# A change to a kernel

A Trainium2 kernel in raw Bass. Each change is traced through the code before it is run; then its result is given, and at the end why.

## The kernel

This version passes the check below. Parts that the changes do not touch are left out, as marked.

~~~python
import concourse.bass as bass
from concourse import mybir
from contextlib import ExitStack
def conv_attn_ssm_moe(nc, x, xT, dw1, pw1, b1, dw2, pw2, b2, gamma, w_zdt, w_xbc, conv_w, conv_b,
                      dt_bias, a_log, d_skip, gnorm_w, norm_w, w_outT, routerT, w1T, w3T, w2T, out):
    fp32, bf16, f32r = mybir.dt.float32, mybir.dt.bfloat16, mybir.dt.float32r
    ALU, ACT, AX = mybir.AluOpType, mybir.ActivationFunctionType, mybir.AxisListType
    P = 128
    TILES = x.shape[0] // P
    NT = 8
    SEQ = NT * P
    C = x.shape[1]
    H, HD, NS = 8, 32, 32
    DI = H * HD
    TAPS = 4
    LAG = 5
    ATANH = [1.0, 0.33333157962211934, 0.20012429465084794, 0.1398064909942622, 0.14087686162896493]
    E, TOP = 8, 2
    HID = w1T.shape[2]
    HC = [(P * k, min(P, HID - P * k)) for k in range(-(-HID // P))]
    TOKENS = TILES * P
    REGION = TOKENS + P
    SLOTS = TOP * TILES + E
    ROW = C + 2
    GROUP = 4
    DIGITS = GROUP + 2
    PAD = TOP * TOKENS
    LN_EPS, RMS_EPS, FLT_EPS = 1e-5, 1e-5, 1.1920928955078125e-07
    ctx = ExitStack()
    with ctx:
        def sb(name, shape, dt=fp32):
            return ctx.enter_context(nc.sbuf_tensor(name, shape, dt))
        def ps(name, shape, dt=fp32):
            return ctx.enter_context(nc.psum_tensor(name, shape, dt))
        def sem(name):
            return ctx.enter_context(nc.semaphore(name))
# ... lines 37 to 52 left out
        XT, X = sb("XT", [P, SEQ]), sb("X", [P, NT, C])
        QH, QL = sb("QH", [P, SEQ], f32r), sb("QL", [P, SEQ], f32r)
        V = sb("V", [P, NT, C])
        PR, PT = sb("PR", [P, SEQ]), sb("PT", [P, SEQ])
        NM, RS, RG = sb("NM", [P, NT]), sb("RS", [P, NT]), sb("RG", [P, NT])
        TA = sb("TA", [P, NT, C])
        BN = sb("BN", [P, NT, 6])
        MV = sb("MV", [P, NT, 2])
        st = sb("st", [P, 7, 4])
        XN = sb("XN", [P, 2, C])
        TR = sb("TR", [P, NT, C])
        XNT = sb("XNT", [P, 2 * P])
        XBC = sb("XBC", [P, 3, TAPS - 1 + SEQ])
        CV, TH = sb("CV", [P, 3, 2 * P]), sb("TH", [P, 3, 2 * P])
        SX = sb("SX", [P, 2, 3, 2 * P])
        CTP = sb("CTP", [P, 2, 2 * P])
        TZ = sb("TZ", [P, 2, DI])
        SZ = sb("SZ", [P, 2, 2, DI])
        dts = sb("dts", [P, 10, 2, H])
        DT = sb("DT", [P, 2, 2, H])
        AD = sb("AD", [P, 64])
        CT = sb("CT", [P, P])
        ECUM, ETOT, DEC = (sb(n, [P, 2, 2, H]) for n in ("ECUM", "ETOT", "DEC"))
# ... lines 76 to 79 left out
        XDT = sb("XDT", [P, 2, DI + HD])
        XW, YO, Y2 = (sb(n, [P, DI]) for n in ("XW", "YO", "Y2"))
        YG = sb("YG", [P, DI])
        BNAT, GT = sb("BNAT", [P, P]), sb("GT", [P, P])
        ED, M = sb("ED", [P, H, P]), sb("M", [P, H, P])
        ST, STE = sb("ST", [P, DI]), sb("STE", [P, DI])
        SQ, SS = sb("SQ", [P, DI]), sb("SS", [P, 1])
        RY = sb("RY", [P, 2, 2])
        YT = sb("YT", [P, 2, P])
        T2 = sb("T2", [P, TILES, C])
        BN2, MV2 = sb("BN2", [P, NT, 6]), sb("MV2", [P, NT, 2])
        rs2 = sb("rs2", [P, 3, NT])
        XA = sb("XA", [P, TOP, NT, ROW])
        VT = sb("VT", [P, 4 * P])
        rT = sb("rT", [P, 64])
        LG, PB, OHS, SA, PM = (sb(n, [P, NT, E]) for n in ("LG", "PB", "OHS", "SA", "PM"))
        OH = sb("OH", [P, TOP, NT, E])
        M8 = sb("M8", [P, NT, 8])
        IX = sb("IX", [P, NT, 8], mybir.dt.uint32)
        IXF = sb("IXF", [P, NT, TOP])
        r8 = sb("r8", [P, 6, NT])
        PCT = sb("PCT", [P, 2, NT, E])
        OFF = sb("OFF", [P, NT + 1, E])
        iota8, ebase = sb("iota8", [P, E]), sb("ebase", [P, E])
        TOK = sb("TOK", [P, NT])
        SLF = sb("SLF", [P, TOP, NT])
        SL = sb("SL", [P, TOP, NT], mybir.dt.uint32)
        ZT = sb("ZT", [P, 2 * E, ROW])
        ZI = sb("ZI", [P, E], mybir.dt.uint32)
        pidx = sb("pidx", [P, 1])
        NTE, CTE = sb("NTE", [P, E]), sb("CTE", [P, E])
        NTI = sb("NTI", [P, E], mybir.dt.int32)
        itile = sb("itile", [P, SLOTS])
        GE = SX[:].rearrange("p a m t -> p (a m t)")[:, 0:SLOTS * E].rearrange("p (t e) -> p t e", e=E)
        TB = sb("TB", [P, 3, SLOTS])
        EXPERT = sb("EXPERT", [P, SLOTS + DIGITS])
        DIGS = sb("DIGS", [P, SLOTS + 1])
        TBI = sb("TBI", [P, 2, SLOTS + 1], mybir.dt.int32)
        W1, W3 = sb("W1", [P, E * HID]), sb("W3", [P, E * HID])
        W2 = sb("W2", [P, E, len(HC), C])
        GX = sb("GX", [P, GROUP, ROW])
        GXT = TA[:, 0:2, :]
        SH = XT[:, 0:2 * HID].rearrange("p (a h) -> p a h", a=2)
        HH = X[:].rearrange("p t c -> p (t c)")[:, 0:2 * HID].rearrange("p (a h) -> p a h", a=2)
        HT = V[:].rearrange("p t c -> p (t c)")[:, 0:2 * len(HC) * P].rearrange("p (a k t) -> p a k t", a=2, t=P)
        YE = sb("YE", [P, GROUP, C])
        DIX = sb("DIX", [P, GROUP, 1], mybir.dt.uint32)
        GATE = sb("GATE", [P, GROUP, 1])
        xg = nc.dram_tensor("rows_by_expert", [E * REGION + E * P, ROW], fp32, kind="Internal").ap()
        yg = nc.dram_tensor("results_by_choice", [PAD + 2 * E * P, C], fp32, kind="Internal").ap()
        pX, pY = ps("pX", [P, 2 * 512]), ps("pY", [P, 2 * 512])
        pa, pb, pc, pd = (ps(n, [P, 512]) for n in ("pa", "pb", "pc", "pd"))
        S = {}
        wide = lambda a, k: a[:, k * SEQ:(k + 1) * SEQ]
        heads = lambda a: a[:].rearrange("p h t -> p (h t)")
        Y01 = [[PR[:], PT[:]], [heads(ED), heads(M)], [wide(W1, 0), wide(W1, 1)], [wide(W3, 0), wide(W3, 1)]]
        Y01 = [[a.rearrange("p (t c) -> p t c", c=C) for a in two] for two in Y01]
        def s(name):
            if name not in S:
                S[name] = sem(name)
            return S[name]
        def upto(eng, name, base, c):
            if not isinstance(base, int):
                eng.wait_ge(s(name), base + c)
            elif base + c > 0:
                eng.wait_ge(s(name), min(base + c, TILES))
        def apart(eng):
            eng.sem_inc(s("apart"), 1)
        class Steps:
            def __init__(self, eng, name, base, c, tiles, per_tile):
                self.eng, self.sem, self.n = eng, s(name), 0
                self.start, self.total = base * per_tile + c * per_tile, tiles * per_tile
            def then(self, ins, last=False):
                self.n += 1
                assert self.n < self.total
                if last:
                    ins.then_inc(self.sem, self.total - self.n + 1)
                    self.n = self.total
                else:
                    ins.then_inc(self.sem, 1)
                self.eng.wait_ge(self.sem, self.start + self.n)
        def there(base, c):
            return not isinstance(base, int) or 0 <= base + c < TILES
        block = ctx.enter_context(nc.Block())
        def batches(eng, step):
            for i in range(2 * NT):
                step(i // NT * NT, i % NT)
            with eng.Fori(2 * NT, TILES - 2 * NT + 1, NT) as base:
                for i in range(NT):
                    step(base, i)
            for i in range(3 * NT - 1):
                step(TILES - NT + i // NT * NT, i % NT)
        NLOAD = 2 + 3 + 2 + 3 + 3 + 2 + 1 + 1
        @block.sync
        def _(sp):
            def load(dst, src):
                sp.dma_start(dst, src).then_inc(s("loaded"), 16)
            row = lambda v, n: v.rearrange("(a n) -> a n", a=1).broadcast_to([P, n])
            sp.dma_start(XT[:], xT[0:P, :]).then_inc(s("xT_loaded"), 16)
            xtok = x.rearrange("(t p) c -> p t c", p=P)
            for h in range(2):
                half = slice(h * NT // 2, (h + 1) * NT // 2)
                sp.dma_start(X[:, half, :], xtok[:, half, :]).then_inc(s(f"x{h}_loaded"), 16)
            col = lambda v: v.rearrange("(p a) -> p a", a=1)
            load(pcol[:, 3:4], col(norm_w))
            load(pcol[:, 4:5], row(gamma, 1))
            load(b2b[:], row(b2, C))
            load(wz[:], w_zdt)
            load(wx[:, 0:DI + 2 * NS], w_xbc)
            sp.wait_ge(s("zeroed"), 1)
            load(cw[:, 0:2, :], conv_w[0:2 * P, :].rearrange("(m p) k -> p m k", p=P))
            load(cw[0:2 * NS, 2, :], conv_w[2 * P:, :])
            for m in range(3):
                part = conv_b[m * P:min((m + 1) * P, DI + 2 * NS)]
                load(cb[0:part.shape[0], m:m + 1], col(part))
            for k, v in enumerate((dt_bias, a_log, d_skip)):
                load(hrow[:, k, :], row(v, H))
            for m in range(2):
                load(gw[:, m:m + 1], col(gnorm_w[m * P:m * P + P]))
            load(wo[:], w_outT.rearrange("(k p) c -> p k c", p=P))
            load(rT[:, 0:E], routerT)
            def load_expert(dst, src):
                sp.dma_start(dst, src).then_inc(s("experts_loaded"), 16)
            load_expert(W1[:].rearrange("p (e h) -> p e h", e=E), w1T.rearrange("e c h -> c e h"))
            load_expert(W3[:].rearrange("p (e h) -> p e h", e=E), w3T.rearrange("e c h -> c e h"))
            for k, (h0, hn) in enumerate(HC):
                load_expert(W2[0:hn, :, k, :], w2T[:, h0:h0 + hn, :].rearrange("e h c -> h e c"))
            def step(base):
                upto(sp, "t_ready", base, NT // 2)
                sp.dma_start(X[:, 0:NT // 2, :], xtok[:, bass.ds(base + NT, NT // 2), :]).then_inc(s("x0_loaded"), 16)
                upto(sp, "projected", base, NT)
                sp.dma_start(XT[:], xT[bass.ds(base * 16 + P, P), :]).then_inc(s("xT_loaded"), 16)
                upto(sp, "t_ready", base, NT)
                sp.dma_start(X[:, NT // 2:, :], xtok[:, bass.ds(base + NT + NT // 2, NT // 2), :]).then_inc(s("x1_loaded"), 16)
            step(0)
            with sp.Fori(NT, TILES - 2 * NT + 1, NT) as base:
                step(base)
            sp.wait_ge(s("zt_ready"), 2)
            sp.dma_start(xg[E * REGION:, :].rearrange("(t p) c -> p t c", p=P), ZT[:, E:, :]).then_inc(s("filled_up"), 16)
            sp.wait_ge(s("zi_ready"), 1)
            for x_ in range(E):
                row = sp.value_load(ZI[0:1, x_:x_ + 1], min_val=x_ * REGION, max_val=x_ * REGION + TOKENS)
                sp.dma_start(xg[bass.ds(row, P), :], ZT[:, x_, :]).then_inc(s("filled_up"), 16)
            sp.wait_ge(s("table_ready"), 1)
            for c_ in range(TOP):
                sp.wait_ge(s(f"scattered{c_}"), 16 * TILES)
            sp.wait_ge(s("filled_up"), 16 * (E + 1))
            def fetch(t, j):
                row = sp.value_load(TBI[0:1, 0, bass.ds(t + j, 1)], min_val=0, max_val=E * REGION + (E - 1) * P)
                if not (isinstance(t, int) and t == 0):
                    sp.wait_ge(s("gxt_ps"), t + j + 1 - GROUP)
                    sp.wait_ge(s("dix_ready"), t + j + 1 - GROUP)
                sp.dma_start(GX[:, j, :], xg[bass.ds(row, P), :]).then_inc(s(f"gx{j}_loaded"), 16)
            for j in range(GROUP):
                fetch(0, j)
            with sp.Fori(GROUP, SLOTS - GROUP + 1, GROUP) as t:
                for j in range(GROUP):
                    fetch(t, j)
            for j in range(GROUP):
                sp.wait_ge(s(f"ye{j}_scattered"), 16 // GROUP * SLOTS)
            def y_load(b):
                for c_ in range(TOP):
                    src = yg[bass.ds(b * NT * P + c_ * TOKENS, NT * P), :].rearrange("(t p) c -> p t c", p=P)
                    sp.dma_start(Y01[b % len(Y01)][c_], src).then_inc(s(f"y{b % len(Y01)}_loaded"), 16)
            for b in range(TILES // NT):
                if b >= len(Y01):
                    sp.wait_ge(s("added"), b + 1 - len(Y01))
                y_load(b)
        @block.tensor
        def _(pe):
            mm = nc.tensor.matmul
            def project_q():
                for h in range(2):
                    last = mm(pX[:, 512 * h:512 * h + 512], pw1s[:], XT[:, 512 * h:512 * h + 512], start=True, stop=True)
                last.then_inc(s("qps"), NT)
            def project_v():
                for j in range(NT):
                    last = mm(pX[:, P * j:P * j + P], XT[:, P * j:P * j + P], pw2s[:], start=True, stop=True)
                last.then_inc(s("projected"), NT)
            def rows_of_x(base, grp):
                upto(pe, "xa_ready", base, 4 * grp - 4)
                upto(pe, "st_ready", base, 2)
                upto(pe, "yo_ready", base, 2)
                if grp:
                    upto(pe, "lg_ready", base, -4)
                for j in range(4):
                    last = nc.tensor.transpose(pd[:, P * j:P * j + P], XA[:, 0, 4 * grp + j, 0:C], ident[:])
                last.then_inc(s("vT_ps"), 4)
            def logits(base, grp):
                upto(pe, "vT_ready", base, 4 * grp - 4)
                for j in range(4):
                    last = mm(pd[:, 64 * j:64 * j + 64], VT[:, P * j:P * j + P], rT[:], start=True, stop=True, skip_group_check=True)
                last.then_inc(s("logits_ps"), 4)
            def step(base, i):
# ... lines 274 to 345 left out
                if there(base, e):
# ... lines 347 to 354 left out
                    last.then_inc(s("yT_ps"), 1)
                if isinstance(base, int) and base == 0 and i == 3:
                    pe.wait_ge(s("setup"), 1)
                if front_a:
# ... lines 359 to 384 left out
                if i == NT - 1 and there(base, NT):
                    if isinstance(base, int):
                        pe.wait_ge(s("xT_loaded"), 16 * (base // NT + 2))
                    else:
                        pe.wait_ge(s("xT_loaded"), base * 2 + 32)
                    upto(pe, "exp_ready", base, NT)
# ... lines 391 to 432 left out
            def x_T(t, j):
                j, t = j % GROUP, t + j // GROUP * GROUP
                pe.wait_ge(s(f"gx{j}_loaded"), t * 4 + 16)
                nc.tensor.transpose(pa[:, 0:P], GX[:, j, 0:C], ident[:]).then_inc(s("gxt_ps"), 1)
            def experts_of(t):
                packed = pe.value_load(TBI[0:1, 1, bass.ds(t, 1)], min_val=0, max_val=E ** DIGITS - 1)
                return [packed // E ** j % E for j in range(DIGITS)]
            def hidden(n, par, expert, between):
                pe.wait_ge(s("gxt_ready"), n)
                cols = bass.ds(expert * HID, HID)
                mm(pX[:, 512 * par:512 * par + HID], GXT[:, par, :], W1[:, cols], start=True, stop=True).then_inc(s("h1_ps"), 1)
                between()
                mm(pY[:, 512 * par:512 * par + HID], GXT[:, par, :], W3[:, cols], start=True, stop=True).then_inc(s("h3_ps"), 1)
            def hidden_T(n, par):
                pe.wait_ge(s("hh_ready"), n)
                if not (isinstance(n, int) and n == 1):
                    pe.wait_ge(s("hT_ready"), n - 1)
                for k, (h0, hn) in enumerate(HC):
                    last = nc.tensor.transpose(pc[0:hn, P * k:P * k + P], HH[:, par, h0:h0 + hn], ident[:])
                last.then_inc(s("hT_ps"), 1)
            def result(n, par, expert):
                pe.wait_ge(s("hT_ready"), n)
                if not isinstance(n, int) or n > 2:
                    pe.wait_ge(s("ye_ready"), n - 2)
                for k, (h0, hn) in enumerate(HC):
                    last = mm((pd, pb)[par][:, 0:C], HT[0:hn, par, k, :], W2[0:hn, bass.ds(expert, 1), k, :], start=k == 0, stop=k == len(HC) - 1)
                last.then_inc(s("y_ps"), 1)
            def group(t):
                experts = experts_of(t)
                for j in range(GROUP):
                    def between():
                        if not (isinstance(t, int) and t + j == SLOTS - 1):
                            x_T(t, j + 1)
                        if not (isinstance(t, int) and t + j == 0):
                            hidden_T(t + j, (j - 1) % 2)
                    hidden(t + j + 1, j % 2, experts[2 + j], between)
                    if not (isinstance(t, int) and t + j < 2):
                        result(t + j - 1, j % 2, experts[j])
            x_T(0, 0)
            group(0)
            with pe.Fori(GROUP, SLOTS - 2 * GROUP + 1, GROUP) as t:
                group(t)
            group(SLOTS - GROUP)
# ... lines 476 to 480 left out
        def _(act):
            A = nc.scalar.activation
# ... lines 483 to 485 left out
            def take_q():
                for h in range(2):
                    q = slice(512 * h, 512 * h + 512)
                    last = A(QH[:, q], pX[:, q], ACT.Identity, bias=pcol[:, 2:3])
                last.then_inc(s("qh_ready"), NT)
            def step(base, i):
# ... lines 492 to 496 left out
                if decays:
# ... lines 498 to 500 left out
                    upto(act, "sx_ready", base, k + 2)
                    A(CTP[0:NS, kpar, :], SX[NS:2 * NS, kpar, 2, :], ACT.Copy).then_inc(s("bc_ready"), 2)
                    upto(act, "dec_in", base, k + 2)
                    A(DEC[:, kpar], R1b[:], ACT.Exp).then_inc(s("dec_exp"), 2)
                if there(base, o):
                    upto(act, "pT_ps", base, o + 1)
                    upto(act, "o_ps", base, o)
                    A(PT[:], pY[:], ACT.Copy).then_inc(s("pt_act"), 1)
                if decays:
                    upto(act, "ct3_ps", base, k + 2)
                    A(CT3[0:48, kpar, :], pb[:, :].bitcast(bf16)[0:48, 0:P], ACT.Copy)
                    A(NCT3[0:48, kpar, :], pb[:, :].bitcast(bf16)[0:48, 0:P], ACT.Copy, scale=-1.0).then_inc(s("ct3_ready"), 2)
                if front_a:
                    upto(act, "norm_ready", base, fa + 2)
# ... lines 515 to 523 left out
                    upto(act, "nau_ready", base, fb + 2)
                    A(dts[:, 2], dts[:, 1], ACT.Exp).then_inc(s("enau_ready"), 2)
                if i == 7 and there(base, -NT):
                    rows_of_x(base, 0)
                if there(base, k):
                    upto(act, "xs_ready", base, k + 1)
                    upto(act, "state_ps", base, k)
                    A(BNAT[:], pa[:, 2 * P:3 * P], ACT.Copy).then_inc(s("bnat_ready"), 1)
                    upto(act, "m_ready", base, k)
                    A(GT[:], pa[:, 3 * P:4 * P], ACT.Copy).then_inc(s("gT_ready"), 1)
                if there(base, i):
                    upto(act, "nm_ready", base, i + 1)
                    upto(act, "pT_ps", base, i)
                    upto(act, "rg_ready", base, i - 1)
                    A(PR[:], pX[:], ACT.Exp, bias=NM[:, i:i + 1], accum_out=RS[:, i:i + 1]).then_inc(s("exp_ready"), 1)
                if there(base, e):
                    upto(act, "yg_ready", base, e + 1)
                    upto(act, "sst_ready", base, e)
                    A(SQ[:], YG[:], ACT.Square, accum_out=SS[:]).then_inc(s("ss_ready"), 1)
                    upto(act, "yT_ps", base, e + 1)
                    A(YT[:].rearrange("p a b -> p (a b)"), pb[:, 0:DI], ACT.Copy).then_inc(s("yT_ready"), 1)
                if front_a:
                    upto(act, "xnT_ps", base, fa + 2)
                    A(XNT[:], pc[:, 0:2 * P], ACT.Copy).then_inc(s("xnT_ready"), 2)
                if there(base, k):
                    upto(act, "d_ps", base, k + 1)
                    A(ED[:].rearrange("p h t -> p (h t)"), pY[:], ACT.Exp).then_inc(s("expD_ready"), 1)
                if front_a:
                    for j in range(2):
                        last = A(TR[:, fa % NT + j, :], TA[:, fa % NT + j, :], ACT.Identity, bias=st[:, 5, j:j + 1], scale=st[:, 6, j:j + 1])
                    last.then_inc(s("tr_ready"), 2)
                if i == 7 and there(base, -NT):
                    rows_of_x(base, 1)
                    upto(act, "xa_ready", base, 0)
                    if not (isinstance(base, int) and base == NT):
                        act.wait_ge(s("scattered1"), base * 16 - 16 * NT)
                    A(XA[:, 1, :, 0:C], XA[:, 0, :, 0:C], ACT.Copy).then_inc(s("xa_copied"), NT)
                if i == NT - 1 and there(base, NT):
                    upto(act, "qps", base, 2 * NT)
                    upto(act, "s_ready", base, NT)
                    take_q()
                if front_a:
                    fo = (fa % NT) * P + TAPS - 1
                    upto(act, "xbc01_ps", base, fa + 2)
                    A(XBC[:, 0:2, fo:fo + 256], pc[:].rearrange("p (m t) -> p m t", m=2), ACT.Copy).then_inc(s("xbc01_evac"), 2)
                    upto(act, "xbc2_ps", base, fa + 2)
                    A(XBC[:, 2, fo:fo + 256], pY[:, 0:256], ACT.Copy).then_inc(s("xbc2_evac"), 2)
                    upto(act, "xbc2_evac", base, fa + 2)
                    upto(act, "sx_ready", base, fa)
                    for m in range(3):
                        last = A(CV[:, m, :], XBC[:, m, fo:fo + 256], ACT.Identity, bias=cb[:, m:m + 1], scale=cw[:, m, 3:4])
                        if m == 1:
                            last.then_inc(s("cv01_evac"), 2)
                    last.then_inc(s("cv_evac"), 2)
                if i == 6 and there(base, -NT):
                    upto(act, "rstd2_ready", base, 0)
                    if not (isinstance(base, int) and base == NT):
                        act.wait_ge(s("scattered0"), base * 16 - 16 * NT)
                    for j in range(NT):
                        last = A(XA[:, 0, j, 0:C], T2[:, bass.ds(base - NT + j, 1), :].rearrange("p a c -> p (a c)"), ACT.Identity, bias=rs2[:, 2, j:j + 1], scale=rs2[:, 1, j:j + 1])
                        if j % 4 == 3:
                            last.then_inc(s("xa_ready"), 4)
                if i == 0 and there(base, 0):
                    upto(act, "projected", base, NT)
                    upto(act, "o_ps", base, 0)
                    A(V[:].rearrange("p j c -> p (j c)"), pX[:], ACT.Copy).then_inc(s("v_copied"), NT)
                if front_b:
                    upto(act, "conv_ready", base, fb + 2)
                    upto(act, "sx_ready", base, fb)
                    A(TH[:], CV[:], ACT.Tanh).then_inc(s("th_ready"), 2)
                if i == 0 and there(base, -2 * NT):
                    upto(act, "lsub_ready", base, -NT)
                    A(PB[:], LG[:], ACT.Exp).then_inc(s("pexp_ready"), NT)
            def rows_of_x(base, grp):
                upto(act, "vT_ps", base, 4 * grp - 4)
                A(VT[:], pd[:], ACT.Copy).then_inc(s("vT_ready"), 4)
            act.wait_ge(s("qps"), NT)
            take_q()
            act.wait_ge(s("loaded"), 16 * NLOAD)
            A(hrow[:, 1, :], hrow[:, 1, :], ACT.Exp).then_inc(s("a_exp"), 1)
            batches(act, step)
            def rows_T(n, par):
                act.wait_ge(s("gxt_ps"), n)
                A(GXT[:, par, :], pa[:, 0:P], ACT.Copy).then_inc(s("gxt_ready"), 1)
            def silu(n, par):
                act.wait_ge(s("h1_ps"), n)
                A(SH[:, par, :], pX[:, 512 * par:512 * par + HID], ACT.Silu).then_inc(s("silu_ready"), 1)
            def gate(t, j):
                n = t + j + 1
                act.wait_ge(s("y_ps"), n)
                act.wait_ge(s("dix_ready"), n)
                if not (isinstance(t, int) and t == 0):
                    act.wait_ge(s(f"ye{j}_scattered"), t * 4)
                A(YE[:, j, :], (pd, pb)[j % 2][:, 0:C], ACT.Copy, scale=GATE[:, j, 0:1]).then_inc(s("ye_ready"), 1)
            def group(t):
                for j in range(GROUP):
                    if not (isinstance(t, int) and t + j == SLOTS - 1):
                        rows_T(t + j + 2, (j + 1) % 2)
                    silu(t + j + 1, j % 2)
                    if j >= 2:
                        gate(t, j - 2)
                    elif not (isinstance(t, int) and t == 0):
                        gate(t - GROUP, GROUP + j - 2)
            A(SS[:], SS[:], ACT.Silu)
            rows_T(1, 0)
            group(0)
            with act.Fori(GROUP, SLOTS - 2 * GROUP + 1, GROUP) as t:
                group(t)
            group(SLOTS - GROUP)
            for j in (2, 1):
                gate(SLOTS - GROUP, GROUP - j)
            for b in range(TILES // NT):
                tiles = slice(b * NT, b * NT + NT)
                act.wait_ge(s("added"), b + 1)
                act.dma_start(out.rearrange("(t p) c -> p t c", p=P)[:, tiles, :], T2[:, tiles, :]).then_inc(s("stored"), 16)
            act.wait_ge(s("stored"), 16 * (TILES // NT))
        @block.gpsimd
        def _(pool):
            g = nc.gpsimd
            g.memset(ident[:], 0.0).then_inc(s("filled"), 1)
            g.memset(cw[:], 0.0)
            g.memset(cb[:], 0.0).then_inc(s("zeroed"), 1)
            for t, v in ((wx[:, DI + 2 * NS:], 0.0), (CTP[:], 0.0), (XBC[:, :, 0:TAPS - 1], 0.0), (AD[:], 0.0), (CT3[:], 0.0),
                         (NCT3[:], 0.0), (ST[:], 0.0), (XDT[:, :, DI:], 0.0), (ones[:], 1.0), (mhalf[:], -0.5)):
                g.memset(t, v)
            g.memset(tri[:], 1.0)
            g.memset(later[:], 0.0)
            g.memset(pick[:], 0.0).then_inc(s("filled"), 1)
            pool.wait_ge(s("filled"), 2)
            g.affine_select(out=tri[:], in_=tri[:], compare_op=ALU.is_ge, fill=0.0, base=0, pattern=[[1, P]], channel_multiplier=-1)
            g.affine_select(out=later[:], in_=later[:], compare_op=ALU.is_ge, fill=-1e30, base=0, pattern=[[1, P]], channel_multiplier=-1)
            for j in range(3):
                g.affine_select(out=pick[:], in_=pick[:], compare_op=ALU.not_equal, fill=1.0, base=-16 * j,
                                pattern=[[-1, 16], [0, P]], channel_multiplier=1).then_inc(s("picked"), 1)
                pool.wait_ge(s("picked"), j + 1)
            g.affine_select(out=ident[:], in_=ident[:], compare_op=ALU.not_equal, fill=1.0, base=0, pattern=[[-1, P]], channel_multiplier=1).then_inc(s("filled"), 1)
            pool.wait_ge(s("filled"), 3)
            g.tensor_copy(identb[:], ident[:]).then_inc(s("consts"), 1)
            g.memset(rT[:, E:], 0.0)
            g.memset(OFF[:], 0.0)
            g.memset(EXPERT[:], 0.0).then_inc(s("iotas"), 1)
            g.memset(ZT[:], 0.0).then_inc(s("zt_ready"), 1)
            lazy = dict(allow_small_or_imprecise_dtypes=True)
            g.iota(iota8[:], [[1, E]], base=0, channel_multiplier=0, **lazy)
            g.iota(TOK[:], [[P, NT]], base=0, channel_multiplier=1, **lazy)
            g.iota(pidx[:], [[0, 1]], base=0, channel_multiplier=1, **lazy)
            g.iota(itile[:], [[1, SLOTS]], base=0, channel_multiplier=0, **lazy)
            g.iota(TB[:, 0, 0:2 * E], [[P, 2 * E]], base=PAD, channel_multiplier=1, **lazy).then_inc(s("iotas"), 1)
            pool.wait_ge(s("iotas"), 2)
            pool.wait_ge(s("zt_ready"), 1)
            g.tensor_copy(ZT[:, :, C + 1], TB[:, 0, 0:2 * E]).then_inc(s("zt_ready"), 1)
            g.tensor_scalar(ebase[:], iota8[:], float(REGION), -1.0, ALU.mult, ALU.add).then_inc(s("iotas"), 1)
            SPREAD = {(4, 1): (2,), (4, 2): (3, 4), (5, 0): (5,), (5, 1): (6,), (5, 3): (7,),
                      (6, 0): (8,), (6, 1): (9,), (6, 2): (10,), (6, 3): (11,),
                      (7, 0): (12,), (7, 1): (13,), (7, 2): (14,), (7, 3): (15,)}
            def norm_for_experts(base):
                upto(pool, "mv2_ready", base, 0)
                steps = Steps(pool, "norm2_steps", base, -NT, NT, 1)
                apart(pool)
                steps.then(g.tensor_scalar(rs2[:, 0, :], MV2[:, :, 1], LN_EPS, 1.0, ALU.add, ALU.mult))
                steps.then(g.tensor_tensor(rs2[:, 1, :], rs2[:, 0, :], mhalf[:, 0:1].broadcast_to([P, NT]), ALU.pow))
                steps.then(g.tensor_tensor(rs2[:, 0, :], MV2[:, :, 0], rs2[:, 1, :], ALU.mult), True)
                apart(pool)
                g.tensor_scalar(rs2[:, 2, :], rs2[:, 0, :], -1.0, 1.0, ALU.mult, ALU.mult).then_inc(s("rstd2_ready"), NT)
            def step(base, i):
                o, k, e = i - 1, i - LAG, i - LAG - 1
                fn = i - 2
                par, half = (k // 2) % 2, k % 2
                last_scatter = isinstance(base, int) and base == TILES + NT
                def scatters(place):
                    if there(base, -2 * NT) and not last_scatter:
                        for j in SPREAD.get((i, place), ()):
                            scatter_rows(j)
                if there(base, k):
                    b3 = lambda t: t[:, par, half, :, None].broadcast_to([P, H, HD])
                    v3 = lambda t: t[:, 0:DI].rearrange("p (h d) -> p h d", h=H)
                    if k % NT != 0:
                        upto(pool, "st_ready", base, k)
                        upto(pool, "ecum_ready", base, k + 1)
                        g.tensor_tensor(v3(STE)[0:NS], v3(ST)[0:NS], ETOT[0:NS, par, half, :, None].broadcast_to([NS, H, HD]), ALU.mult).then_inc(s("ste_ready"), 1)
                    else:
                        pool.sem_inc(s("ste_ready"), 1)
                if there(base, e):
                    upto(pool, "y2_ready", base, e + 1)
                    upto(pool, "sz_ready", base, e + 1)
                    upto(pool, "ss_ready", base, e)
                    upto(pool, "yT_ps", base, e)
                    g.tensor_tensor(YG[:], Y2[:], SZ[:, (e // 2) % 2, e % 2, :], ALU.mult).then_inc(s("yg_ready"), 1)
                scatters(0)
                if there(base, k):
                    upto(pool, "xdt_ready", base, k + 1)
                    upto(pool, "dec_exp", base, k + 1)
                    upto(pool, "state_ps", base, k)
                    g.tensor_tensor(v3(XW), v3(XDT[:, k % 2, :]), b3(DEC), ALU.mult).then_inc(s("xw_ready"), 1)
                scatters(1)
                if there(base, e):
                    upto(pool, "ss_ready", base, e + 1)
                    upto(pool, "t2_ready", base, e)
                    apart(pool)
                    g.tensor_scalar(RY[:, 0, 0:1], SS[:], 1.0 / DI, RMS_EPS, ALU.mult, ALU.add).then_inc(s("sst_ready"), 1)
                    upto(pool, "sst_ready", base, e + 1)
                    g.tensor_tensor(RY[:, 1, 0:1], RY[:, 0, 0:1], mhalf[:, 0:1], ALU.pow).then_inc(s("ry_ready"), 1)
                last_norm = isinstance(base, int) and base == TILES
                scatters(2)
                if i == 5 and last_norm:
                    norm_for_experts(base)
                if i == 3 and there(base, -2 * NT):
                    upto(pool, "slots_ready", base, -NT)
                    upto(pool, "xb_ready", base, -NT)
                    upto(pool, "xa_copied", base, -NT)
                    apart(pool)
                    for j in range(2 * NT if last_scatter else 2):
                        scatter_rows(j)
                scatters(3)
                if i == 5 and there(base, -NT) and not last_norm:
                    norm_for_experts(base)
                if i % 2 == 0 and there(base, fn):
                    mean, var = MV[:, fn % NT:fn % NT + 2, 0], MV[:, fn % NT:fn % NT + 2, 1]
                    upto(pool, "mv_ready", base, fn + 2)
                    steps = Steps(pool, "norm_steps", base, fn, 2, 2)
                    upto(pool, "tr_ready", base, fn)
                    apart(pool)
                    g.tensor_scalar(st[:, 0, 0:2], var, 1.0, LN_EPS, ALU.mult, ALU.add)
                    g.tensor_scalar(st[:, 2, 0:2], mean, -1.0, 0.0, ALU.mult, ALU.add)
                    steps.then(g.tensor_scalar(st[:, 0, 2:4], var, 1.0 + FLT_EPS, LN_EPS * FLT_EPS, ALU.mult, ALU.add))
                    steps.then(g.tensor_tensor(st[:, 4, 0:4], st[:, 0, 0:4], mhalf[:, 0:1].broadcast_to([P, 4]), ALU.pow), True)
                    apart(pool)
                    g.tensor_scalar(st[:, 6, 0:2], st[:, 4, 0:2], 1.0, 1.0, ALU.mult, ALU.add)
                    g.tensor_tensor(st[:, 5, 0:4].rearrange("p (a b) -> p a b", a=2), st[:, 4, 0:4].rearrange("p (a b) -> p a b", a=2),
                                    st[:, 2, None, 0:2].broadcast_to([P, 2, 2]), ALU.mult).then_inc(s("norm_ready"), 2)
                if i == 0 and there(base, 0):
                    upto(pool, "v_copied", base, NT)
                    g.tensor_tensor(V[:], V[:], b2b[:, None, :].broadcast_to([P, NT, C]), ALU.add).then_inc(s("v_ready"), NT)
            def scatter_rows(j):
                g.indirect_dma_start(xg, bass.IndirectOffsetOnAxis(ap=SL[:, j // NT, j % NT:j % NT + 1], axis=0), XA[:, j // NT, j % NT, :], None).then_inc(s(f"scattered{j // NT}"), 16)
            pool.wait_ge(s("loaded"), 16 * NLOAD)
            batches(pool, step)
            def put(t, j):
                pool.wait_ge(s("ye_ready"), t + j + 1)
                apart(pool)
                g.indirect_dma_start(yg, bass.IndirectOffsetOnAxis(ap=DIX[:, j, :], axis=0), YE[:, j, :], None).then_inc(s(f"ye{j}_scattered"), 16)
            with pool.Fori(0, SLOTS - GROUP + 1, GROUP) as t:
                for j in range(GROUP):
                    put(t, j)
        @block.vector
        def _(dve):
            v = nc.vector
            tt, ts, stt = v.tensor_tensor, v.tensor_scalar, v.scalar_tensor_tensor
            def take_ql():
                for h in range(2):
                    q = slice(512 * h, 512 * h + 512)
                    last = stt(QL[:, q], pX[:, q], pcol[:, 2:3], QH[:, q].bitcast(fp32), ALU.add, ALU.subtract)
                last.then_inc(s("q_ready"), NT)
            def route_a(base):
                bc = lambda a: a[:, :, None].broadcast_to([P, NT, E])
                steps = Steps(dve, "route_a_steps", base, -2 * NT, NT, 4)
                then = steps.then
                upto(dve, "xa_copied", base, -NT)
                v.tensor_copy(XA[:, 0, :, C + 1], TOK[:])
                ts(XA[:, 1, :, C + 1], TOK[:], float(TOKENS), None, ALU.add)
                upto(dve, "pexp_ready", base, -NT)
                then(v.tensor_reduce(r8[:, 1, :], PB[:], AX.X, ALU.add))
                then(v.reciprocal(r8[:, 2, :], r8[:, 1, :]))
                then(ts(TOK[:], TOK[:], float(NT * P), None, ALU.add))
                then(tt(PB[:], PB[:], bc(r8[:, 2, :]), ALU.mult))
                apart(dve)
                for j in range(NT):
                    last = v.max(M8[:, j, :], PB[:, j, :])
                then(last)
                apart(dve)
                for j in range(NT):
                    last = v.max_index(IX[:, j, :], M8[:, j, :], PB[:, j, :])
                then(last)
                then(tt(r8[:, 3, :], M8[:, :, 0], M8[:, :, 1], ALU.add))
                then(ts(r8[:, 4, :], r8[:, 3, :], 1e-9, None, ALU.add))
                then(v.reciprocal(r8[:, 5, :], r8[:, 4, :]))
                for c_ in range(TOP):
                    last = tt(XA[:, c_, :, C], M8[:, :, c_], r8[:, 5, :], ALU.mult)
                last.then_inc(s("xb_ready"), NT)
                then(v.tensor_copy(IXF[:], IX[:, :, 0:TOP]))
                for c_ in range(TOP):
                    last = tt(OH[:, c_], iota8[:, None, :].broadcast_to([P, NT, E]), bc(IXF[:, :, c_]), ALU.is_equal)
                then(last, True)
                tt(OHS[:], OH[:, 0], OH[:, 1], ALU.add).then_inc(s("onehot_ready"), NT)
            def route_b(base):
                steps = Steps(dve, "route_b_steps", base, -2 * NT, NT, 4)
                then = steps.then
                upto(dve, "places_read", base, -NT)
                for j in range(NT):
                    then(tt(OFF[:, j + 1, :], OFF[:, j, :], PCT[:, 1, j, :], ALU.add))
                then(tt(SA[:], PCT[:, 0], OFF[:, 0:NT, :], ALU.add))
                then(v.tensor_copy(OFF[:, 0, :], OFF[:, NT, :]))
                then(tt(SA[:], SA[:], ebase[:, None, :].broadcast_to([P, NT, E]), ALU.add))
                for c_ in range(TOP):
                    then(tt(PM[:], OH[:, c_], SA[:], ALU.mult))
                    then(v.tensor_reduce(SLF[:, c_, :], PM[:], AX.X, ALU.add), c_ == TOP - 1)
                v.tensor_copy(SL[:], SLF[:]).then_inc(s("slots_ready"), NT)
            def step(base, i):
# ... lines 822 to 830 left out
                CUM = p3(0)
                def conv(tap, m):
                    fo = (fb % NT) * P
                    return stt(CV[:, m, :], XBC[:, m, fo + tap:fo + tap + 256], cw[:, m, tap:tap + 1], CV[:, m, :], ALU.mult, ALU.add)
# ... lines 835 to 870 left out
                if there(base, e):
# ... lines 872 to 874 left out
                    if e % NT != 0:
                        upto(dve, "yo_ready", base, e + 1)
                        last = tt(v3(Y2), y_heads, v3(YO), ALU.add)
                    else:
                        last = v.tensor_copy(v3(Y2), y_heads)
                    last.then_inc(s("y2_ready"), 1)
# ... lines 881 to 921 left out
                if there(base, o):
                    upto(dve, "rg_ready", base, o + 1)
                    upto(dve, "o_ps", base, o + 1)
                    if o % 4 == 0:
                        if isinstance(base, int):
                            dve.wait_ge(s(f"x{o // 4}_loaded"), 16 * (base // NT + 1))
                        else:
                            dve.wait_ge(s(f"x{o // 4}_loaded"), base * 2 + 16)
                    stt(TA[:, o % NT, :], pa[:, 0:C], RG[:, o % NT:o % NT + 1], X[:, o % NT, :], ALU.mult, ALU.add).then_inc(s("t_ready"), 1)
# ... lines 931 to 974 left out
                if there(base, k):
                    if k % NT != 0:
                        upto(dve, "ste_ready", base, k + 1)
                        tt(ST[0:NS, :], STE[0:NS, :], pd[0:NS, DI:2 * DI], ALU.add).then_inc(s("st_ready"), 1)
                    else:
                        upto(dve, "state_ps", base, k + 1)
                        v.tensor_copy(ST[0:NS, :], pd[0:NS, DI:2 * DI]).then_inc(s("st_ready"), 1)
# ... lines 982 to 987 left out
            def take_logits(base, grp):
                upto(dve, "logits_ps", base, 4 * grp - 4)
                v.tensor_copy(LG[:, 4 * grp:4 * grp + 4, :], pd[:, 0:256].rearrange("p (j w) -> p j w", j=4)[:, :, 0:E]).then_inc(s("lg_ready"), 4)
# ... lines 991 to 1013 left out
            dve.wait_ge(s("iotas"), 3)
            dve.wait_ge(s("route_b_steps"), 4 * TILES)
            dve.wait_ge(s("slots_ready"), TILES)
            then(tt(NTE[:], runs, ebase[:], ALU.add))
            then(ts(NTE[:], NTE[:], pidx[:, 0:1], 1.0, ALU.add, ALU.add))
# ... lines 1019 to 1040 left out
            def gated(n, par):
                dve.wait_ge(s("silu_ready"), n)
                dve.wait_ge(s("h3_ps"), n)
                tt(HH[:, par, :], SH[:, par, :], pY[:, 512 * par:512 * par + HID], ALU.mult).then_inc(s("hh_ready"), 1)
            def turned(n, par):
                dve.wait_ge(s("hT_ps"), n)
                v.tensor_copy(HT[:, par].rearrange("p k t -> p (k t)"), pc[:, 0:P * len(HC)]).then_inc(s("hT_ready"), 1)
            def take_gates(t, j):
                dve.wait_ge(s(f"gx{j}_loaded"), t * 4 + 16)
                if not (isinstance(t, int) and t == 0):
                    dve.wait_ge(s(f"ye{j}_scattered"), t * 4)
                v.tensor_copy(DIX[:, j, :], GX[:, j, C + 1:C + 2])
                v.tensor_copy(GATE[:, j, :], GX[:, j, C:C + 1]).then_inc(s("dix_ready"), 1)
            def group(t):
                for j in range(GROUP):
                    if not (isinstance(t, int) and t + j == 0):
                        turned(t + j, (j - 1) % 2)
                    gated(t + j + 1, j % 2)
                    take_gates(t, j)
            group(0)
            with dve.Fori(GROUP, SLOTS - 2 * GROUP + 1, GROUP) as t:
                group(t)
            group(SLOTS - GROUP)
            turned(SLOTS, 1)
            for b in range(TILES // NT):
                dve.wait_ge(s(f"y{b % len(Y01)}_loaded"), 16 * TOP * (b // len(Y01) + 1))
                tiles = T2[:, b * NT:b * NT + NT, :]
# ... lines 1068 to 1070 left out
def kernel(**inputs):
    import numpy as _np
    import concourse.bacc as _bacc
    from concourse import mybir as _mybir
    from concourse.bass_utils import run_bass_kernel_spmd as _run
    a = {name: _np.asarray(v) for name, v in inputs.items()}
    x = a["x"]
# ... lines 1078 to 1099 left out
    for name, v in laid_out.items():
        v = _np.ascontiguousarray(v)
        arrays[f"in_{name}_dram"] = v
        args.append(nc.dram_tensor(f"in_{name}_dram", v.shape, _mybir.dt.from_np(v.dtype), kind="ExternalInput").ap())
    out = nc.dram_tensor("out_dram", (batch * height * width, chans), _mybir.dt.from_np(x.dtype), kind="ExternalOutput").ap()
# ... lines 1105 to 1108 left out
~~~

## The check

Each version is built for the chip and then run in the instruction-level simulator with its race detector on. The run must end, and the outputs must be finite and agree with the reference within bounds. A version can fail by a data race, a semaphore race, a deadlock, NaN or inf, wrong values, a read of memory that it has not written, or a refusal by the build. The simulator fills memory that was never written with NaN and refuses most reads of bytes that still belong to an earlier tile.

## Change 1, to the kernel above

~~~diff
--- before.py
+++ after.py
@@ -222,7 +222,7 @@
                 sp.dma_start(xg[bass.ds(row, P), :], ZT[:, x_, :]).then_inc(s("filled_up"), 16)
             sp.wait_ge(s("table_ready"), 1)
             for c_ in range(TOP):
-                sp.wait_ge(s(f"scattered{c_}"), 16 * TILES)
+                sp.wait_ge(s(f"scattered{c_}"), 16 * (TILES + c_ * NT))
             sp.wait_ge(s("filled_up"), 16 * (E + 1))
             def fetch(t, j):
                 row = sp.value_load(TBI[0:1, 0, bass.ds(t + j, 1)], min_val=0, max_val=E * REGION + (E - 1) * P)
@@ -554,10 +554,6 @@
                     last.then_inc(s("tr_ready"), 2)
                 if i == 7 and there(base, -NT):
                     rows_of_x(base, 1)
-                    upto(act, "xa_ready", base, 0)
-                    if not (isinstance(base, int) and base == NT):
-                        act.wait_ge(s("scattered1"), base * 16 - 16 * NT)
-                    A(XA[:, 1, :, 0:C], XA[:, 0, :, 0:C], ACT.Copy).then_inc(s("xa_copied"), NT)
                 if i == NT - 1 and there(base, NT):
                     upto(act, "qps", base, 2 * NT)
                     upto(act, "s_ready", base, NT)
@@ -594,6 +590,10 @@
                 if i == 0 and there(base, -2 * NT):
                     upto(act, "lsub_ready", base, -NT)
                     A(PB[:], LG[:], ACT.Exp).then_inc(s("pexp_ready"), NT)
+                if i == 1 and there(base, -2 * NT):
+                    upto(act, "xa_ready", base, -NT)
+                    act.wait_ge(s("scattered1"), base * 16 - 16 * NT)
+                    A(XA[:, 1, :, 0:C], XA[:, 0, :, 0:C], ACT.Copy).then_inc(s("xa_copied"), NT)
             def rows_of_x(base, grp):
                 upto(act, "vT_ps", base, 4 * grp - 4)
                 A(VT[:], pd[:], ACT.Copy).then_inc(s("vT_ready"), 4)
@@ -674,8 +674,8 @@
             g.tensor_copy(ZT[:, :, C + 1], TB[:, 0, 0:2 * E]).then_inc(s("zt_ready"), 1)
             g.tensor_scalar(ebase[:], iota8[:], float(REGION), -1.0, ALU.mult, ALU.add).then_inc(s("iotas"), 1)
             SPREAD = {(4, 1): (2,), (4, 2): (3, 4), (5, 0): (5,), (5, 1): (6,), (5, 3): (7,),
-                      (6, 0): (8,), (6, 1): (9,), (6, 2): (10,), (6, 3): (11,),
-                      (7, 0): (12,), (7, 1): (13,), (7, 2): (14,), (7, 3): (15,)}
+                      (6, 1): (8,), (6, 2): (9,), (6, 3): (10,),
+                      (7, 1): (11,), (7, 2): (12,), (7, 3): (13,), (0, 1): (14,), (0, 2): (15,)}
             def norm_for_experts(base):
                 upto(pool, "mv2_ready", base, 0)
                 steps = Steps(pool, "norm2_steps", base, -NT, NT, 1)
@@ -691,7 +691,7 @@
                 par, half = (k // 2) % 2, k % 2
                 last_scatter = isinstance(base, int) and base == TILES + NT
                 def scatters(place):
-                    if there(base, -2 * NT) and not last_scatter:
+                    if there(base, (-2 if i else -3) * NT) and not (last_scatter and i):
                         for j in SPREAD.get((i, place), ()):
                             scatter_rows(j)
                 if there(base, k):
@@ -754,6 +754,7 @@
                 if i == 0 and there(base, 0):
                     upto(pool, "v_copied", base, NT)
                     g.tensor_tensor(V[:], V[:], b2b[:, None, :].broadcast_to([P, NT, C]), ALU.add).then_inc(s("v_ready"), NT)
+            pool.sem_inc(s("scattered1"), 16 * NT)
             def scatter_rows(j):
                 g.indirect_dma_start(xg, bass.IndirectOffsetOnAxis(ap=SL[:, j // NT, j % NT:j % NT + 1], axis=0), XA[:, j // NT, j % NT, :], None).then_inc(s(f"scattered{j // NT}"), 16)
             pool.wait_ge(s("loaded"), 16 * NLOAD)
@@ -778,7 +779,7 @@
                 bc = lambda a: a[:, :, None].broadcast_to([P, NT, E])
                 steps = Steps(dve, "route_a_steps", base, -2 * NT, NT, 4)
                 then = steps.then
-                upto(dve, "xa_copied", base, -NT)
+                dve.wait_ge(s("scattered1"), base * 16 - 16 * NT)
                 v.tensor_copy(XA[:, 0, :, C + 1], TOK[:])
                 ts(XA[:, 1, :, C + 1], TOK[:], float(TOKENS), None, ALU.add)
                 upto(dve, "pexp_ready", base, -NT)
~~~

### Trace

1. The hunks in order.
   - sync: the final wait on `scattered1` rises from 16·TILES to 16·(TILES + NT); `scattered0` keeps 16·TILES.
   - scalar, i == 7: the copy `XA[:, 1, :, 0:C]` from `XA[:, 0, :, 0:C]`, its two waits and its `xa_copied` increment leave.
   - scalar, i == 1: the same copy returns one batch step later, guarded by `there(base, -2 * NT)`, with waits on `xa_ready` and `scattered1`.
   - gpsimd, `SPREAD`: rows 8 to 13 move to i = 6 and 7, and rows 14 and 15 move to (0, 1) and (0, 2).
   - gpsimd, `scatters`: the guard becomes `there(base, (-2 if i else -3) * NT) and not (last_scatter and i)`.
   - gpsimd: `pool.sem_inc(s("scattered1"), 16 * NT)` is added before the batches.
   - vector, `route_a`: the wait on `xa_copied` becomes a wait on `scattered1`.

2. Final count, as intended. The bias is 16·8 = 128, and each batch adds eight scatters of 16, which is 128. With TILES/8 batches the total is 128 + 16·TILES = 16·(TILES + NT). That agrees with the sync wait provided each row 8 to 15 is scattered once per batch. The number of scatters actually issued is taken up in steps 6 and 7.

3. The moved copy. At base = 16 it handles tiles 0 to 7: `upto(act, "xa_ready", base, -NT)` waits for 8, and `scattered1` waits for 16·16 − 128 = 128, which the bias supplies. At base = 24 it waits for `xa_ready` 16 and `scattered1` 256, meaning the bias plus eight scatters of batch 0. The next overwrite of `XA[:, 0, j, 0:C]` is at i == 6 of the same base on the same engine, behind `scattered0` ≥ base·16 − 128. Those scatters follow the pool's `upto(pool, "xa_copied", base, -NT)` at i == 3, so the copy has finished its read. The intended order closes here. Base = 8 is excluded because 8 − 16 is negative.

4. `route_a` without `xa_copied`. It writes `XA[:, 0, :, C + 1]` and `XA[:, 1, :, C + 1]`. Is slot 0 still being scattered? The new wait names only `scattered1`. Slot 0 is covered indirectly if the logits of this batch were taken first: `logits_ps` follows `vT_ready`, then `vT_ps`, then `xa_ready`, which ACT gives after its `scattered0` wait. `take_logits` is printed, but its call and the call of `route_a` are in left-out lines of vector `step`, so their order is not settled here. The columns C + 1 are other bytes than the 0:C that ACT copies at the same time.

5. Does the new wait in `route_a` make a cycle? It needs rows 14 and 15, issued by pool at i = 0 after `xdt_ready`, `dec_exp` and `ss_ready`. `ss_ready` needs `yg_ready`, which needs DVE's `y2_ready`. A cycle would need `route_a` to stand ahead of those in i = 0. Its place is left out, so no claim is made.

6. The guard at i = 0. The definition is `return not isinstance(base, int) or 0 <= base + c < TILES`. For a loop register it returns True whatever `c` is. The offset −3·NT means "the batch scattered by the previous base", valid only from base = 24.
   - Static trips: base = 0 and 8 give −24 and −16, both False.
   - Loop: `eng.Fori(2 * NT, TILES - 2 * NT + 1, NT)` starts at base = 16, where 16 − 24 = −8 should be False but the register makes `there` True.
   - Tail: base = TILES − 8, TILES and TILES + 8 give TILES − 32, TILES − 24 and TILES − 16, and `last_scatter and i` lets i = 0 through. These are right for a long enough run.

   Does the loop execute? It runs when TILES ≥ 32. The value of TILES is not printed as a number, but `if b >= len(Y01)` with four entries is written for more than four batches, and a loop that never ran would be pointless. The old guard with −2·NT was exact here, since 16 − 16 = 0.

7. First loop trip, base = 16, i = 0, pool. `scatters(1)` finds `(0, 1): (14,)` and issues `scatter_rows(14)`: offsets `SL[:, 1, 6:7]`, data `XA[:, 1, 6, :]`. `scatters(2)` issues row 15 with `SL[:, 1, 7:8]` and `XA[:, 1, 7, :]`.
   - Who has written `SL`? The printed writer is `v.tensor_copy(SL[:], SLF[:])` in `route_b`, which works for batch base − 16. Its first run is therefore at base = 16, and the pool receives its result only through `slots_ready` at i == 3.
   - Who has written `XA[:, 1]`? The copy in ACT is at i == 1 of base = 16, and columns C and C + 1 come from `route_a` of the same base.
   - No printed memset touches `SL` or `XA`: the gpsimd list names `ident`, `cw`, `cb`, `wx`, `CTP`, `XBC`, `AD`, `CT3`, `NCT3`, `ST`, `XDT`, `ones`, `mhalf`, `tri`, `later` and `pick`, and later `rT`, `OFF`, `EXPERT`, `ZT`.

   So the two indirect DMAs take row offsets from bytes never written, and carry rows never written. An offset taken from the NaN fill read as uint32 is also far outside `xg`. No wait stands before these scatters that could delay them until `slots_ready`.

8. What follows if the run got past that. The two extra scatters add 32 to `scattered1`. At base = 24 the wait for 256 is met by 128 + 32 + six scatters (rows 8 to 13, 96), so ACT would overwrite `XA[:, 1]` while rows 14 and 15 are still being read. The DMA section of the Trainium skill says a semaphore shared by several DMAs in flight can be filled by another DMA's completions; here it is the 32 of the two extra scatters that fills the count. The final sync wait would also be met early. These are later consequences.

9. The remaining rows. At base = 16, rows 0 to 13 follow the pool's waits at i == 3, and (6, 0) and (7, 0) are simply unused now. The last batch issues all sixteen at i == 3 under `last_scatter`. These places close.

10. Weighing. The fault of step 7 is met on every schedule, in the first loop trip, before `route_b` has ever produced `SL`. The short count of step 8 and the unordered overwrite come a batch later and would surface as a data race or a semaphore race. The early DMA against DVE's later write of `SL` is also unordered, so a race report could conceivably come first. The forecast is a failure by reading unwritten `SL` and `XA` bytes, or by the out-of-range row they name.

Verdict before the run: it reads memory that it has not written, or goes out of bounds (chance of passing: 4 in 100).

### Result

The version read memory that it had not written, or went out of bounds.

~~~text
RuntimeError: Attempt to read data for sbuf tensor SL (id: 99) accessed memory that's uninitialized
~~~

## Trying a fix

Steps 6 and 7 found it: `SL` in the message is the offset operand of `scatter_rows(14)`, admitted at base 16, i = 0. The guard needs an integer there, so gpsimd alone must unroll batch 16; this keeps rows 14 and 15 late, and every count.

~~~diff
--- before.py
+++ after.py
@@ -162,8 +162,8 @@
             return not isinstance(base, int) or 0 <= base + c < TILES
         block = ctx.enter_context(nc.Block())
-        def batches(eng, step):
-            for i in range(2 * NT):
+        def batches(eng, step, head=2):
+            for i in range(head * NT):
                 step(i // NT * NT, i % NT)
-            with eng.Fori(2 * NT, TILES - 2 * NT + 1, NT) as base:
+            with eng.Fori(head * NT, TILES - 2 * NT + 1, NT) as base:
                 for i in range(NT):
                     step(base, i)
@@ -759,5 +759,5 @@
                 g.indirect_dma_start(xg, bass.IndirectOffsetOnAxis(ap=SL[:, j // NT, j % NT:j % NT + 1], axis=0), XA[:, j // NT, j % NT, :], None).then_inc(s(f"scattered{j // NT}"), 16)
             pool.wait_ge(s("loaded"), 16 * NLOAD)
-            batches(pool, step)
+            batches(pool, step, 3)
             def put(t, j):
                 pool.wait_ge(s("ye_ready"), t + j + 1)
~~~

On gpsimd base 16 becomes an integer, so −8 closes the guard; the register loop starts at 24, where batch 0 has its slots. Then `scattered1` receives eight scatters per batch on top of the bias, and the waits for 256 and 16·(TILES + NT) are exact. The risks are TILES below 40, which would leave that loop empty, and the left-out place of `route_a`, whose new wait could deadlock or leave a race. `route_a` also waits for `pexp_ready`, which makes a cycle unlikely. Chance of passing: 84 in 100.

The patched version stopped with an error in the simulator.

~~~text
RuntimeError: Attempt to update semaphore #113 scattered1 in software dma but it must start at 0 and instead its value is 128
~~~

### A second try, on top of the first

The read of `SL` no longer stops the run; a fault that it hid now shows. The message says that the DMA semaphore `scattered1` holds 128 at a software DMA update where it must start at 0. That 128 is 16·NT from `pool.sem_inc(s("scattered1"), 16 * NT)`, added by the change. The Trainium skill's DMA section likewise asks for 0 at first DMA use. The bias must go, and the three counts fall by 128: sync waits for 16·TILES, scalar and vector for 16·base − 256. At base 16 that is 0, with no earlier scatter to await. Skipping that wait needs an integer base there on scalar and vector too, so the default head of `batches` becomes 3, which unrolls batch 16 on every engine that uses it.

~~~diff
--- before.py
+++ after.py
@@ -162,5 +162,5 @@
             return not isinstance(base, int) or 0 <= base + c < TILES
         block = ctx.enter_context(nc.Block())
-        def batches(eng, step, head=2):
+        def batches(eng, step, head=3):
             for i in range(head * NT):
                 step(i // NT * NT, i % NT)
@@ -223,5 +223,5 @@
             sp.wait_ge(s("table_ready"), 1)
             for c_ in range(TOP):
-                sp.wait_ge(s(f"scattered{c_}"), 16 * (TILES + c_ * NT))
+                sp.wait_ge(s(f"scattered{c_}"), 16 * TILES)
             sp.wait_ge(s("filled_up"), 16 * (E + 1))
             def fetch(t, j):
@@ -593,5 +593,6 @@
                 if i == 1 and there(base, -2 * NT):
                     upto(act, "xa_ready", base, -NT)
-                    act.wait_ge(s("scattered1"), base * 16 - 16 * NT)
+                    if not (isinstance(base, int) and base == 2 * NT):
+                        act.wait_ge(s("scattered1"), base * 16 - 32 * NT)
                     A(XA[:, 1, :, 0:C], XA[:, 0, :, 0:C], ACT.Copy).then_inc(s("xa_copied"), NT)
             def rows_of_x(base, grp):
@@ -755,5 +756,4 @@
                     upto(pool, "v_copied", base, NT)
                     g.tensor_tensor(V[:], V[:], b2b[:, None, :].broadcast_to([P, NT, C]), ALU.add).then_inc(s("v_ready"), NT)
-            pool.sem_inc(s("scattered1"), 16 * NT)
             def scatter_rows(j):
                 g.indirect_dma_start(xg, bass.IndirectOffsetOnAxis(ap=SL[:, j // NT, j % NT:j % NT + 1], axis=0), XA[:, j // NT, j % NT, :], None).then_inc(s(f"scattered{j // NT}"), 16)
@@ -780,5 +780,6 @@
                 steps = Steps(dve, "route_a_steps", base, -2 * NT, NT, 4)
                 then = steps.then
-                dve.wait_ge(s("scattered1"), base * 16 - 16 * NT)
+                if not (isinstance(base, int) and base == 2 * NT):
+                    dve.wait_ge(s("scattered1"), base * 16 - 32 * NT)
                 v.tensor_copy(XA[:, 0, :, C + 1], TOK[:])
                 ts(XA[:, 1, :, C + 1], TOK[:], float(TOKENS), None, ALU.add)
~~~

`scattered1` now starts at 0. Base 24 waits for 128, the eight scatters of batch 0, and base TILES + 8 waits for 16·TILES − 128, all earlier batches; sync waits for the full 16·TILES. The printed integer forms, such as the `xT_loaded` count of 64 at base 16, equal the register forms. The left-out lines must agree as well, and the unseen place of `route_a` could still give a deadlock or a race. Chance of passing: 80 in 100.

The patched version passed the check.

The run confirms that the early scatters and the refused bias are gone together; it was not on a chip. It cures both faults and adds no order: rows 14 and 15 stay late, at the price of a third unrolled batch. The first try's "must unroll" was too strict. An integer base on gpsimd alone is enough to close the guard at base 16, but moving those rows back to i = 7 would close it too, at the cost of that postponement. The second try unrolls batch 16 on every engine that uses `batches` so that scalar and vector can skip their waits there, not for the guard. No run tested the skipped waits or the wider unrolling alone.

## Why change 1 failed

The deciding rule comes from the code of `there`: it tests a range only for an integer base and lets every loop register through. Before the change, that was harmless here, because offset −2·NT is already in range at the loop's first base, and each scatter stood at i = 3 or later of its trip, behind `slots_ready`.

The second rule, which the first repair uncovered, is that a semaphore updated by software DMAs, such as gpsimd's scatters here, is at 0 when its first such DMA updates it, so it cannot carry a bias that stands for scatters never made.

A chip would be harmed too by the early scatters: leftover SBUF bytes would be taken as row numbers, so rows could land anywhere in `xg` or at an invalid address, which the Trainium skill's hang page links to DMA aborts (not run).

The trace in hindsight. The forecast was right about the first failure; steps 6 and 7 decide it and hold. Steps 2 and 3 counted the bias correctly, but asked only whether the totals agree, not whether a DMA semaphore may start above 0. The first repair kept the bias and failed on that.

Steps 4 and 5 left the places of the `route_a` and `take_logits` calls open. The pass shows no deadlock or race from them in the patched version, but does not settle where they stand. Step 10's "on every schedule" also rests on the unprinted call of `route_b`; the message confirms the run made, not every schedule.

The early count of step 8 is absent from the patched version: without bias or extra scatters, base 24 waits for 24·16 − 256 = 128, exactly batch 0's eight scatters on `scattered1`.

To carry over. When work is postponed to a later trip of a peeled loop, check that its guard is really evaluated for a register base, and trace the loop's first trip to see whether the postponed batch exists yet. When a count is biased to suit the first trip, check also that its semaphore may start above 0.
